# A change to a kernel

A Trainium2 kernel in raw Bass. Each change is traced through the code before it is run; then its result is given, and at the end why.

## The inputs

From the reference program:

~~~python
kernel_name = 'mk_gnn_preln_d1_gnn_r8_7851a4'
~~~

The reference program's inputs, by name, type and shape:

~~~text
x: float32 [12500, 128]
src: int32 [200000]
dst: int32 [200000]
L0_gnn_Wl0: float32 [128, 256]
L0_gnn_bl0: float32 [256]
L0_gnn_Wr0: float32 [128, 256]
L0_gnn_g0: float32 [256]
L0_gnn_b0: float32 [256]
L0_gnn_Wl1: float32 [256, 256]
L0_gnn_bl1: float32 [256]
L0_gnn_Wr1: float32 [256, 256]
L0_gnn_g1: float32 [256]
L0_gnn_b1: float32 [256]
L0_gnn_Wl2: float32 [256, 128]
L0_gnn_bl2: float32 [128]
L0_gnn_Wr2: float32 [256, 128]
~~~

## The kernel

This version passes the check below. Parts that the changes do not touch are left out, as marked.

~~~python
import concourse.bass as bass
from concourse import mybir
from contextlib import ExitStack
P = 128
NODES = 12500
EDGES = 200000
IN_C, HID, OUT_C = 128, 256, 128
EPS = 1e-5
BLOCKS = -(-NODES // P)
PADDED = BLOCKS * P
LAST_ROWS = NODES - (BLOCKS - 1) * P
TILES = -(-EDGES // P)
WALK = TILES + BLOCKS - 1
KCH = -(-WALK // P)
STEPS = KCH * P
# ... lines 16 to 24 stand in the diff
TAB_ROWS = STEPS
PAD_EDGES = TAB_ROWS * P - EDGES
BUCKETS = BLOCKS + 1
NO_NODE = 1 << 20
CH = 2 * P
CHUNKS = PADDED // CH
DEPTH = 4
WIDE = 8
GROUPS = 3
OUT_PARTS = 7
LAST_COLS = NODES - (CHUNKS - 1) * CH
def gnn_kernel(nc, x, src, dst, Wl0, bl0, Wr0, g0, b0, Wl1, bl1, Wr1, g1, b1, Wl2, bl2, Wr2, out):
# ... lines 37 to 41 left out
    ds = bass.ds
    ctx = ExitStack()
    with ctx:
        def sb(name, shape, dt=f32):
            return ctx.enter_context(nc.sbuf_tensor(name, shape, dt))
        def sem(name):
            return ctx.enter_context(nc.semaphore(name))
        def dram(name, shape, dt=f32):
            return nc.dram_tensor(name, shape, dt, kind="Internal").ap()
# ... lines 51 to 56 stand in the diff
        big = sb("big", [P, 3, PADDED])
        ring = sb("ring", [P, PER_IT, HID])
        onehot = sb("onehot", [P, PER_IT, P])
        idx_all = sb("idx_all", [P, STEPS], i32)
        rel_all = sb("rel_all", [P, STEPS])
        node_row = sb("node_row", [1, STEPS], i32)
        idx_now = sb("idx_now", [P, 2, HALF], i32)
        w0 = sb("w0", [P, 2, HID])
        w1 = sb("w1", [P, 2, 2, HID])
        w2 = sb("w2", [P, 2, 2 * OUT_C])
        cols = sb("cols", [P, 6, 2])
        bl2_col = sb("bl2_col", [P, 1])
# ... lines 69 to 71 left out
        ones = sb("ones", [P, P])
# ... lines 73 to 76 left out
        degrees = sb("degrees", [P, BLOCKS])
        firsts = sb("firsts", [P, KCH], i32)
        firsts_f = sb("firsts_f", [P, KCH])
        ends = sb("ends", [P, BLOCKS - 1])
# ... lines 81 to 84 left out
        stats = sb("stats", [P, 2 * CHUNKS, 6])
        rstd = sb("rstd", [P, BLOCKS])
        bn_mv = sb("bn_mv", [P, 2, 2])
        bn_scale = sb("bn_scale", [P, 2])
        bn_shift = sb("bn_shift", [P, 2])
        bn_tmp = sb("bn_tmp", [P, 2])
        outside = sb("outside", [P, 1], i32)
# ... lines 92 to 97 stand in the diff
        rel_f = big[:, 2, 3 * STEPS:4 * STEPS]
        starts_below = big[:, 2, 4 * STEPS:4 * STEPS + KCH * (BLOCKS - 1)].rearrange("p (c b) -> p c b", c=KCH)
        below = big[:, 2, 6 * STEPS:6 * STEPS + KCH * (BLOCKS - 1)].rearrange("p (c b) -> p c b", c=KCH)
        inside = big[:, 2, 4 * STEPS:5 * STEPS]
        src_by_edge, dst_by_edge = (big[:, 0, k * STEPS:(k + 1) * STEPS].bitcast(i32) for k in range(2, 4))
        bucket_i = big[:, 0, 4 * STEPS:5 * STEPS].bitcast(i32)
        bucket = big[:, 0, 5 * STEPS:6 * STEPS]
        sort_area = big[:, 0, 6 * STEPS:6 * STEPS + 8 * P].rearrange("p (k n) -> p k n", n=P)
        in_bucket, counts, base, before, earlier, bucket_no = (sort_area[:, k, 0:BUCKETS] for k in range(6))
# ... lines 107 to 110 left out
        ln_area = ring[:, 0:2, :].rearrange("p a c -> p (a c)")
        mv = ln_area[:, 0:2 * BLOCKS].rearrange("p (b s) -> p b s", s=2)
        nbias = ln_area[:, 2 * BLOCKS:3 * BLOCKS]
        x_nat = big[:, 1, :].rearrange("p (b f) -> p b f", f=IN_C)
        ps = ctx.enter_context(nc.psum_tensor("ps", [P, 8, 512], f32))
# ... lines 116 to 142 left out
        s_edgeT = sem("s_edgeT")
        s_edges = sem("s_edges")
# ... lines 145 to 154 left out
        s_tables = sem("s_tables")
        s_zero = sem("s_zero")
        s_idx = sem("s_idx")
        s_half = sem("s_half")
        s_rows = [sem(f"s_rows{k}") for k in range(PER_IT // PART)]
        s_hot = sem("s_hot")
        s_sum = sem("s_sum")
        s_acc = sem("s_acc")
        s_late_idx = sem("s_late_idx")
# ... lines 164 to 176 left out
        s_z = sem("s_z")
        s_bnst = sem("s_bnst")
        s_bnvar = sem("s_bnvar")
        s_bnsd = sem("s_bnsd")
# ... lines 181 to 194 stand in the diff
        s_finT = sem("s_finT")
        s_res = sem("s_res")
        s_out = sem("s_out")
        def chunks_of(u, depth=DEPTH):
            return CHUNKS // depth + (1 if u < CHUNKS % depth else 0)
        def each_chunk(eng, body, depth=DEPTH, before=None):
            turns = CHUNKS // depth
            for g in range(GROUPS if before else 1):
                first, last = (g * turns // GROUPS, (g + 1) * turns // GROUPS) if before else (0, turns)
                if before:
                    before(g)
                if g == 0:
                    for u in range(depth):
                        body(u, u, 0)
                with eng.Fori(max(first, 1), last) as t:
                    for u in range(depth):
                        body(t * depth + u, u, t)
            body(CHUNKS - 1, 0, turns)
# ... lines 213 to 218 stand in the diff
        def last_chunk(n):
            return isinstance(n, int) and n == CHUNKS - 1
        def if_irregular(eng):
            eng.wait_ge(s_outside, 1)
            return eng.If(nc.values_load(outside[0:1, 0:1], engines=[eng.engine], min_val=0, max_val=STEPS * P) > 0)
        block = ctx.enter_context(nc.Block())
        @block.sync
        def _(sp):
# ... lines 227 to 235 left out
            for g in range(GROUPS):
                first, end = (2 * n for n in group(g))
                full = min(end, BLOCKS - 1)
                sp.dma_start(x_nat[:, first:full, :],
                             x[first * P:full * P, :].rearrange("(b p) f -> p b f", p=P)).then_inc(s_x[g], 16)
            sp.dma_start(x_nat[0:LAST_ROWS, BLOCKS - 1, :], x[(BLOCKS - 1) * P:NODES, :]).then_inc(s_x[GROUPS - 1], 16)
            with if_irregular(sp):
                flat = [tab.rearrange("t e -> (t e)") for tab in (src_tab, dst_tab)]
                full = PAD_EDGES // P
                left = PAD_EDGES - full * P
                for k, (tab, edges) in enumerate(zip(flat, (src, dst))):
                    sp.dma_start(tab[0:EDGES].rearrange("(a n) -> a n", a=16),
                                 edges.rearrange("(a n) -> a n", a=16)).then_inc(s_tabs, 16)
                    sp.dma_start(tab[EDGES:EDGES + full * P].rearrange("(a n) -> a n", n=P),
                                 pads[0:full, k, :]).then_inc(s_tabs, 16)
# ... lines 251 to 253 left out
                with nc.allow_non_contiguous_dma(reason="only for edges that come unsorted"):
                    for tab, to in ((src_tab, src_by_edge), (dst_tab, dst_by_edge)):
                        sp.dma_start(to, tab[0:TAB_ROWS, :].rearrange("t e -> e t")).then_inc(s_by_edge, 16)
# ... lines 257 to 265 left out
            def store_h0(n, u, t):
                sp.wait_ge(s_h0, (n + 1) * 2)
                sp.dma_start(tb0[:, ds(n * 2, 2), :],
                             h0_stage[:, u, :].rearrange("p (j f) -> p j f", j=2)).then_inc(s_h0_out[u], 16)
            each_chunk(sp, store_h0, WIDE)
            for u in range(WIDE):
                sp.wait_ge(s_h0_out[u], 16 * chunks_of(u, WIDE))
            sp.sem_inc(s_tables, 1)
            sp.wait_ge(s_summed, 1)
            sp.dma_start(degree_dram.rearrange("(a n) -> a n", a=1), big[0:1, 2, :]).then_inc(s_degree_out, 16)
            sp.wait_ge(s_degree_out, 16)
            sp.dma_start(degrees[:, :], degree_dram.rearrange("(p j) -> p j", j=BLOCKS)).then_inc(s_degree, 16)
            sp.wait_ge(s_inv, 1)
            sp.dma_start(inverse_dram.rearrange("(p j) -> p j", j=BLOCKS), degrees[:, :]).then_inc(s_inv_out, 16)
            sp.wait_ge(s_inv_out, 16)
            for g in range(GROUPS):
                first, end = (CH * n for n in group(g))
# ... lines 283 to 312 stand in the diff
                sp.wait_ge(s_res, end // 2)
                full = min(end, BLOCKS - 1)
                sp.dma_start(out[first * P:full * P, :].rearrange("(b p) f -> p b f", p=P),
                             x_nat[:, first:full, :]).then_inc(s_out, 16)
            sp.dma_start(out[body_rows:NODES, :], x_nat[0:LAST_ROWS, BLOCKS - 1, :]).then_inc(s_out, 16)
            sp.wait_ge(s_out, 16 * (OUT_PARTS + 1))
        @block.gpsimd
        def _(pool):
# ... lines 321 to 324 left out
            pool.memset(x_nat[:, BLOCKS - 1, :], 0.0).then_inc(s_pads, 1)
# ... lines 326 to 328 left out
            pool.iota(block_end[:, :], [[P, BLOCKS - 1]], base=P, channel_multiplier=0, **f).then_inc(s_const, 1)
            pool.iota(block_no[:, :], [[1, BLOCKS - 1]], base=0, channel_multiplier=0, **f).then_inc(s_const, 1)
            pool.iota(step_no[:, :], [[P, KCH]], base=0, channel_multiplier=1, **f).then_inc(s_const, 1)
            pool.memset(ones[:, :], 1.0).then_inc(s_const, 1)
            with if_irregular(pool):
                with pool.Fori(0, TAB_ROWS) as t:
                    pool.wait_ge(s_place, t + 1)
                    pool.sem_inc(s_begin, 1)
                    for k, tab in enumerate((src_tab, dst_tab)):
# ... lines 338 to 342 left out
                pool.sem_inc(s_order, 1)
# ... lines 344 to 349 left out
                        ).then_inc(s_nat, 16)
            pool.wait_ge(s_edges, 2)
            pool.memset(big[:, 2, :], 0.0).then_inc(s_zero, 1)
# ... lines 353 to 369 stand in the diff
                            out=ring[:, 0, 0:width], out_offset=None, in_=table[layer][:, :],
                            in_offset=bass.IndirectOffsetOnAxis(ap=idx_now[:, 0, 0:1].bitcast(u32), axis=0),
                        ).then_inc(s_late_rows, 16)
        @block.scalar
        def _(act):
            for k, w in enumerate((Wl0, Wr0)):
                act.dma_start(w0[:, k, :], w).then_inc(s_weights, 16)
            for k, w in enumerate((Wl1, Wr1)):
                act.dma_start(w1[:, k], w.rearrange("(k p) n -> p k n", p=P)).then_inc(s_weights, 16)
            for k, w in enumerate((Wl2, Wr2)):
                act.dma_start(w2[:, :, k * OUT_C:(k + 1) * OUT_C],
                              w.rearrange("(k p) n -> p k n", p=P)).then_inc(s_weights, 16)
            with nc.allow_non_contiguous_dma(reason="vectors over the features"):
                for k, v in enumerate((bl0, g0, b0, bl1, g1, b1)):
                    act.dma_start(cols[:, k, :], v.rearrange("(m p) -> p m", p=P)).then_inc(s_weights, 16)
                act.dma_start(bl2_col[:, :], bl2.rearrange("(p a) -> p a", a=1)).then_inc(s_weights, 16)
            def group_sd(g):
                first, end = (2 * n for n in group(g))
                act.wait_ge(s_var, g + 1)
                nc.scalar.activation(rstd[:, first:end], rstd[:, first:end], ACT.Sqrt).then_inc(s_sd, 1)
                act.wait_ge(s_lncoef, g + 1)
            def normalise(n, u, t):
                wait(act, s_h0T, n - (WIDE - 1))
                wait(act, s_h0_out[u], t * 16)
                blocks, biases, scales = (a[:, ds(n * 2, 2)] for a in (x_nat, nbias, rstd))
                for j in range(2):
                    nc.scalar.activation(h0_stage[:, u, j * P:(j + 1) * P], blocks[:, j, :], ACT.Relu,
                                         bias=biases[:, j:j + 1], scale=scales[:, j:j + 1]).then_inc(s_h0, 1)
# ... lines 398 to 407 stand in the diff
            def evacuate_z(n, u, t):
                act.wait_ge(s_zmm, n + 1)
                z = big[:, 0:2, ds(n * CH, CH)]
                for m in range(2):
                    nc.scalar.activation(z[:, m, :], ps[:, u, m * CH:(m + 1) * CH], ACT.Identity,
                                         bias=cols[:, 0, m:m + 1]).then_inc(s_z, 1)
            each_chunk(act, evacuate_z, WIDE)
# ... lines 415 to 418 left out
            def relu_chunk(n, u, staged):
                z = big[:, 0:2, ds(n * CH, CH)]
                for m in range(2):
# ... lines 422 to 435 stand in the diff
            act.wait_ge(s_pmm, CHUNKS)
            stage_indices(2)
            act.wait_ge(s_summed, 3)
            def stage_result(n, u, t):
                wait(act, s_finT, n - (DEPTH - 1))
                nc.scalar.activation(h_stage[:, u, 0, :], big[:, 0, ds(n * CH, CH)], ACT.Copy).then_inc(s_fin, 1)
            each_chunk(act, stage_result)
        @block.tensor
        def _(pe):
            pe.sem_inc(s_sum, 2)
            pe.wait_ge(s_const, 6)
            pe.wait_ge(s_insides, 1)
            nc.tensor.matmul(ps[:, 0, 0:1], ones[:, :], inside_sum, start=True, stop=True).then_inc(s_total, 1)
            with if_irregular(pe):
                with pe.Fori(0, TAB_ROWS) as t:
                    pe.wait_ge(s_onehot, t + 1)
                    nc.tensor.matmul(ps[:, 0, 0:BUCKETS], ones[:, :], in_bucket, start=True, stop=True).then_inc(s_tally, 1)
                with pe.Fori(TAB_ROWS, 2 * TAB_ROWS) as t:
                    pe.wait_ge(s_onehot, t + 1)
                    nc.tensor.matmul(ps[:, 0, 0:BUCKETS], ones[:, :], in_bucket, start=True, stop=True)
                    nc.tensor.matmul(ps[:, 1, 0:BUCKETS], is_before, in_bucket, start=True, stop=True).then_inc(s_tally, 1)
                pe.wait_ge(s_cmp, KCH)
                for c in range(KCH):
                    last = nc.tensor.matmul(ps[:, 0, 0:BLOCKS - 1], ones[:, :], starts_below[:, c, :],
                                            start=(c == 0), stop=(c == KCH - 1))
                last.then_inc(s_counts, 1)
            pe.wait_ge(s_natf, 1)
            pe.wait_ge(s_outside, 1)
            for k, nat in enumerate((src_f, rel_f)):
                for c in range(KCH):
                    last = nc.tensor.transpose(ps[:, 4 * k + c // 4, (c % 4) * P:(c % 4 + 1) * P],
                                               nat[:, c * P:(c + 1) * P], ident[:, :])
                last.then_inc(s_edgeT, 1)
            def transpose_h0(n, u, t):
                pe.wait_ge(s_h0, (n + 1) * 2)
                wait(pe, s_h0ev, n - (WIDE - 1))
                for j in range(2):
                    last = nc.tensor.transpose(ps[:, u, j * P:(j + 1) * P], h0_stage[:, u, j * P:(j + 1) * P],
                                               ident[:, :])
                last.then_inc(s_h0T, 1)
            pe.wait_ge(s_edges, 2)
# ... lines 477 to 490 stand in the diff
                                                        start=True, stop=True)
                                continue
# ... lines 493 to 501 stand in the diff
                        second = ones[:, :] if layer == 0 else ring[:, 0, P:2 * P]
                        nc.tensor.matmul(ps[:, 0, P:2 * P], second, onehot[:, 0, :], start=True,
                                         stop=True).then_inc(s_late_sum, 1)
            sum_edges(0)
            pe.wait_ge(s_weights, 16 * 13)
            def z_mean_part(n, u):
                pe.wait_ge(s_mean, n + 1)
                for m in range(2):
                    last = nc.tensor.matmul(ps[:, u, m * CH:(m + 1) * CH], w0[:, 0, m * P:(m + 1) * P],
                                            big[:, 1, ds(n * CH, CH)], start=False, stop=True, skip_group_check=True)
                last.then_inc(s_zmm, 1)
            def z_chunk(n, u, t):
                wait(pe, s_z, (n - (WIDE - 1)) * 2)
                for m in range(2):
                    nc.tensor.matmul(ps[:, u, m * CH:(m + 1) * CH], w0[:, 1, m * P:(m + 1) * P],
                                     big[:, 0, ds(n * CH, CH)], start=(m == 0), stop=False, skip_group_check=True)
                if not isinstance(n, int) or n >= Z_LAG:
                    z_mean_part(n - Z_LAG, (u - Z_LAG) % WIDE)
            Z_LAG = 6
            pe.wait_ge(s_summed, 1)
            each_chunk(pe, z_chunk, WIDE)
# ... lines 523 to 529 stand in the diff
                    for k in range(2):
# ... lines 531 to 559 stand in the diff
                wait(pe, s_res, n - (DEPTH - 1))
                for j in range(2):
                    last = nc.tensor.transpose(ps[:, u, j * P:(j + 1) * P], h_stage[:, u, 0, j * P:(j + 1) * P],
                                               ident[:, :])
                last.then_inc(s_finT, 1)
            each_chunk(pe, transpose_result)
        @block.vector
        def _(dve):
            V = nc.vector
            done = {s_dve: 0, s_sort: 0}
            def link(ins, s=s_dve):
                done[s] += 1
# ... lines 572 to 577 stand in the diff
            dst_tiles = dst_nat.rearrange("p (c e) -> p c e", e=P)
            link(V.tensor_scalar(first_node[:, :], dst_tiles[:, :, 0], float(PADDED - P), None, ALU.min))
            def places_in_windows(last_one):
                for c in range(KCH):
# ... lines 582 to 586 left out
            link(V.scalar_tensor_tensor(out=inside, in0=rel_f, scalar=float(P), in1=inside, op0=ALU.is_lt, op1=ALU.mult))
            V.reduce_sum(inside_sum, inside, mybir.AxisListType.X).then_inc(s_insides, 1)
            dve.wait_ge(s_total, 1)
            V.tensor_scalar(outside[:, :], ps[:, 0, 0:1], -1.0, float(EDGES), ALU.mult, ALU.add).then_inc(s_outside, 1)
            with if_irregular(dve):
# ... lines 592 to 598 left out
                with dve.Fori(0, TAB_ROWS) as t:
                    V.tensor_scalar(in_bucket, bucket_no, bucket[:, ds(t, 1)], None, ALU.is_equal).then_inc(s_onehot, 1)
                    dve.wait_ge(s_tally, t + 1)
                    V.tensor_tensor(counts, counts, ps[:, 0, 0:BUCKETS], ALU.add).then_inc(s_tallied, 1)
# ... lines 603 to 605 left out
                with dve.Fori(TAB_ROWS, 2 * TAB_ROWS) as t:
# ... lines 607 to 609 left out
                    V.tensor_tensor(before, base, ps[:, 1, 0:BUCKETS], ALU.add).then_inc(s_tallied, 1)
                    dve.wait_ge(s_tallied, t * 4 - (4 * TAB_ROWS - TAB_ROWS - 1))
                    V.tensor_tensor(base, base, ps[:, 0, 0:BUCKETS], ALU.add)
                    V.tensor_tensor(earlier, before, in_bucket, ALU.mult).then_inc(s_tallied, 1)
# ... lines 614 to 620 left out
                    dve.sem_inc(s_place, 1)
# ... lines 622 to 628 left out
                link(V.tensor_scalar(ends[:, :], ps[:, 0, 0:BLOCKS - 1], 1.0, None, ALU.max), s_sort)
                link(V.tensor_tensor(ends[:, :], ends[:, :], block_no[:, :], ALU.add), s_sort)
                for c in range(KCH):
                    left = V.tensor_scalar(below[:, c, :], ends[:, :], step_no[:, c:c + 1], 0.0, ALU.is_le, ALU.add,
# ... lines 633 to 635 left out
                link(V.tensor_scalar(first_node[:, :], block_of[:, :], float(P), None, ALU.mult), s_sort)
                link(V.tensor_tensor(tile_no[:, :], step_no[:, :], block_of[:, :], ALU.subtract), s_sort)
                dve.sem_inc(s_ids, 1)
                dve.wait_ge(s_nat, 16 * 2 * KCH)
                places_in_windows(lambda ins: link(ins, s_sort))
            link(V.tensor_copy(first_node_i[:, :], first_node[:, :]))
# ... lines 642 to 651 stand in the diff
                def block_stats(into, blocks, count):
                    for j in range(count):
                        V.bn_stats(into[:, j, :], blocks[:, j, :]).then_inc(s_lnst, 1)
                with dve.Fori(first // DEPTH, end // DEPTH) as q:
                    block_stats(stats[:, ds(q * (2 * DEPTH), 2 * DEPTH), :], x_nat[:, ds(q * (2 * DEPTH), 2 * DEPTH), :],
                                2 * DEPTH)
                left = 2 * (end % DEPTH)
                block_stats(stats[:, 2 * end - left:2 * end, :], x_nat[:, 2 * end - left:2 * end, :], left)
                first, end = 2 * first, 2 * end
                dve.wait_ge(s_lnst, end)
                mean_g, half_diff, rstd_g, stats_g = mv[:, first:end, 0], mv[:, first:end, 1], rstd[:, first:end], stats[:, first:end]
                link(V.tensor_tensor(mean_g, stats_g[:, :, 1], stats_g[:, :, 4], ALU.add))
                link(V.tensor_scalar(mean_g, mean_g, 0.5, None, ALU.mult))
                link(V.tensor_tensor(half_diff, mean_g, stats_g[:, :, 4], ALU.subtract))
                link(V.tensor_tensor(half_diff, half_diff, half_diff, ALU.mult))
                link(V.tensor_tensor(rstd_g, stats_g[:, :, 2], stats_g[:, :, 5], ALU.add))
                link(V.scalar_tensor_tensor(out=rstd_g, in0=rstd_g, scalar=1.0 / IN_C, in1=half_diff,
                                            op0=ALU.mult, op1=ALU.add))
                V.tensor_scalar(rstd_g, rstd_g, EPS, None, ALU.add).then_inc(s_var, 1)
                dve.wait_ge(s_sd, g + 1)
                link(V.reciprocal(rstd_g, rstd_g))
                V.scalar_tensor_tensor(out=nbias[:, first:end], in0=mean_g, scalar=-1.0, in1=rstd_g,
                                       op0=ALU.mult, op1=ALU.mult).then_inc(s_lncoef, 1)
            def keep_h0T(n, u, t):
# ... lines 676 to 681 stand in the diff
                dve.wait_ge(s_h0, 2 * end)
                V.memset(big[:, 1, first * CH:end * CH], 0.0).then_inc(s_zero, 1)
            dve.wait_ge(s_node_row, 16)
# ... lines 685 to 705 stand in the diff
                    V.tensor_tensor(sums, sums, step[:, 0:P], ALU.add).then_inc(s_acc, 1)
                else:
                    first = 1 if layer == 0 else 0
                    sums = big[:, first:first + 2, ds(node, P)]
                    V.tensor_tensor(sums, sums, step.rearrange("p (m c) -> p m c", m=2), ALU.add).then_inc(s_acc, 1)
            def nodes_of(first, count):
                _, values = nc.values_load_multi_w_load_instructions(
                    node_row[0:1, ds(first, count)], engines=[mybir.EngineType.DVE],
                    min_val=0, max_val=PADDED - P,
# ... lines 715 to 741 stand in the diff
                            V.scalar_tensor_tensor(out=onehot[:, 0, :], in0=iota_row[:, :], scalar=rel,
                                                   in1=big[:, 2, ds(node, P)], op0=ALU.is_equal,
                                                   op1=ALU.mult).then_inc(s_late_hot, 1)
                        dve.wait_ge(s_late_sum, count)
                        sections, step = (slice(0, 1), ps[:, 0, 0:P]) if layer == 2 else \
                            (slice(1, 3) if layer == 0 else slice(0, 2), ps[:, 0, 0:2 * P])
                        sums = big[:, sections, ds(node, P)]
                        V.tensor_tensor(sums, sums, step.rearrange("p (m c) -> p m c", c=P), ALU.add).then_inc(s_late_acc, 1)
                        dve.wait_ge(s_late_acc, count)
                dve.sem_inc(s_summed, 1)
# ... lines 752 to 755 left out
            def chunk_stats(n):
                c = LAST_COLS if last_chunk(n) else CH
# ... lines 758 to 761 left out
            def mean_and_stats(n, u, t):
                both = big[:, 1:3, ds(n * CH, CH)]
                V.tensor_tensor(both[:, 0, :], both[:, 0, :], both[:, 1, :], ALU.mult).then_inc(s_mean, 1)
# ... lines 765 to 767 left out
            each_chunk(dve, mean_and_stats, WIDE, before=lambda g: dve.wait_ge(s_inv_all[g], 16))
            for n in range(CHUNKS - LAG, CHUNKS):
                dve.wait_ge(s_z, (n + 1) * 2)
                chunk_stats(n)
            def batch_norm(layer):
                dve.wait_ge(s_bnst, 2 * CHUNKS * (layer + 1))
# ... lines 774 to 776 left out
                V.tensor_scalar(bn_tmp[:, :], bn_mv[:, :, 1], EPS, None, ALU.add).then_inc(s_bnvar, 1)
                dve.wait_ge(s_bnsd, layer + 1)
                link(V.reciprocal(bn_tmp[:, :], bn_tmp[:, :]))
                link(V.tensor_tensor(bn_scale[:, :], bn_tmp[:, :], cols[:, 3 * layer + 1, :], ALU.mult))
                link(V.tensor_tensor(bn_tmp[:, :], bn_mv[:, :, 0], bn_scale[:, :], ALU.mult))
# ... lines 782 to 798 stand in the diff
            def keep_rows_2(n, u, t):
# ... lines 800 to 811 stand in the diff
                V.tensor_tensor(here, here, ps[:, u, 0:CH], ALU.add).then_inc(s_res, 1)
            each_chunk(dve, add_result)
_INS = ["x", "src", "dst", "L0_gnn_Wl0", "L0_gnn_bl0", "L0_gnn_Wr0", "L0_gnn_g0", "L0_gnn_b0", "L0_gnn_Wl1",
# ... lines 815 to 830 left out
~~~

## The check

Each version is built for the chip and then run in the instruction-level simulator with its race detector on. The run must end, and the outputs must be finite and agree with the reference within bounds. A version can fail by a data race, a semaphore race, a deadlock, NaN or inf, wrong values, a read of memory that it has not written, or a refusal by the build. The simulator fills memory that was never written with NaN and refuses most reads of bytes that still belong to an earlier tile.

## Change 1, to the kernel above

~~~diff
--- before.py
+++ after.py
@@ -16,9 +16,13 @@
 HALF = 8
 PER_IT = 2 * HALF
 PART = HALF // 2
-ITERS = -(-TILES // PER_IT)
-MAIN = ITERS * PER_IT
-LATE = STEPS - MAIN
+IN_TURN = (PER_IT, PER_IT - 1, PER_IT)
+ITERS = [-(-TILES // n) for n in IN_TURN]
+BASE = [sum(ITERS[:layer]) for layer in range(4)]
+MAIN = [n * t for n, t in zip(IN_TURN, ITERS)]
+LATE = [STEPS - m for m in MAIN]
+LATE_BASE = [sum(LATE[:layer]) for layer in range(3)]
+assert min(LATE) >= 0 and min(ITERS) >= BLOCKS
 FULL_C = TILES // P
 FULL_TILES = EDGES // P - FULL_C * P
 LEFT = EDGES % P
@@ -51,6 +55,7 @@
         src_tab = dram("src_tab", [TAB_ROWS, P], i32)
         dst_tab = dram("dst_tab", [TAB_ROWS, P], i32)
         node_dram = dram("node_dram", [STEPS], i32)
+        input_dram = [None, dram("input1", [CHUNKS, P, 2 * CH]), dram("input2", [CHUNKS, P, 2 * CH])]
         degree_dram = dram("degree_dram", [PADDED])
         inverse_dram = dram("inverse_dram", [PADDED])
         table = [dram("table0", [PADDED, IN_C]), dram("table1", [PADDED, HID]), dram("table2", [PADDED, OUT_C])]
@@ -92,6 +97,7 @@
         row_stage = ring[:, 0:2 * DEPTH, :].rearrange("p (u j) c -> p u j c", u=DEPTH)
         h0_stage = ring[:, 2 * DEPTH:4 * DEPTH, :]
         h_stage = ring[:, 2 * DEPTH:4 * DEPTH, :].rearrange("p (u j) c -> p u j c", u=DEPTH)
+        own_slot = [None, ring[:, PER_IT - 1, :].rearrange("p (k c) -> p k c", k=2), ring[:, PER_IT - 2:PER_IT, P:2 * P]]
         src_nat = big[:, 2, 0:STEPS].bitcast(i32)
         dst_nat = big[:, 2, STEPS:2 * STEPS].bitcast(i32)
         src_f = big[:, 2, 2 * STEPS:3 * STEPS]
@@ -181,14 +187,16 @@
         s_bn = sem("s_bn")
         s_h = sem("s_h")
         s_rowmm = sem("s_rowmm")
-        s_selfmm = sem("s_selfmm")
         s_rowev = sem("s_rowev")
-        s_selfev = sem("s_selfev")
+        s_bias = sem("s_bias")
+        s_input_out = [None] + [[sem(f"s_input{layer}_out{u}") for u in range(DEPTH)] for layer in (1, 2)]
+        s_own = sem("s_own")
+        s_own_acc = sem("s_own_acc")
         s_row_out = [sem(f"s_row_out{u}") for u in range(DEPTH)]
         s_h2 = sem("s_h2")
         s_pmm = sem("s_pmm")
         s_pev = sem("s_pev")
-        s_self2 = sem("s_self2")
+        s_bias2 = sem("s_bias2")
         s_p_out = [sem(f"s_p_out{u}") for u in range(DEPTH)]
         s_x_again = sem("s_x_again")
         s_fin = sem("s_fin")
@@ -213,6 +221,10 @@
         def group(g):
             turns = CHUNKS // WIDE
             return g * turns // GROUPS * WIDE, CHUNKS if g == GROUPS - 1 else (g + 1) * turns // GROUPS * WIDE
+        def in_half(layer, h):
+            return min(HALF, IN_TURN[layer] - h * HALF)
+        def half_free(layer, h, i):
+            return i * 2 + (2 * BASE[layer] + h + 1)
         def wait(eng, s, value):
             if not isinstance(value, int) or value > 0:
                 eng.wait_ge(s, value)
@@ -283,30 +295,38 @@
                 sp.dma_start(big[:, 2, first:end],
                              inverse_dram[first:end].rearrange("(a n) -> a n", a=1).to_broadcast([P, end - first])
                              ).then_inc(s_inv_all[g], 16)
-            tb1 = table[1].rearrange("(b p) f -> p b f", p=P)
-            def store_1(n, u, t):
-                sp.wait_ge(s_rowev, n + 1)
-                sp.dma_start(tb1[:, ds(n * 2, 2), :], row_stage[:, u]).then_inc(s_row_out[u], 16)
-            each_chunk(sp, store_1)
-            for u in range(DEPTH):
-                sp.wait_ge(s_row_out[u], 16 * chunks_of(u))
-            sp.sem_inc(s_tables, 1)
-            tb2 = table[2].rearrange("(b p) f -> p b f", p=P)
-            def store_2(n, u, t):
-                sp.wait_ge(s_pev, n + 1)
-                sp.dma_start(tb2[:, ds(n * 2, 2), :],
-                             row_stage[:, u, 0, :].rearrange("p (j f) -> p j f", j=2)).then_inc(s_p_out[u], 16)
-            each_chunk(sp, store_2)
-            for u in range(DEPTH):
-                sp.wait_ge(s_p_out[u], 16 * chunks_of(u))
-            sp.sem_inc(s_tables, 1)
             body_rows = (BLOCKS - 1) * P
-            for part in range(OUT_PARTS):
-                sp.wait_ge(s_sum, 2 + 2 * (2 * ITERS + 2 * (part + 1)))
-                first, end = (b * BLOCKS // OUT_PARTS for b in (part, part + 1))
-                full = min(end, BLOCKS - 1)
-                sp.dma_start(x_nat[:, first:full, :],
-                             x[first * P:full * P, :].rearrange("(b p) f -> p b f", p=P)).then_inc(s_x_again, 16)
+            def stores(layer, width, staged, rows_staged, rows_out):
+                to = table[layer].rearrange("(b p) f -> p b f", p=P)
+                def store(n, u, t):
+                    sp.wait_ge(staged, (n + 1) * 2)
+                    sp.dma_start(input_dram[layer][ds(n, 1)].rearrange("a p c -> p (a c)"),
+                                 h_stage[:, u].rearrange("p j c -> p (j c)")).then_inc(s_input_out[layer][u], 16)
+                    sp.wait_ge(rows_staged, n + 1)
+                    rows = row_stage[:, u] if width == CH else row_stage[:, u, 0, :].rearrange("p (j f) -> p j f", j=2)
+                    sp.dma_start(to[:, ds(n * 2, 2), :], rows).then_inc(rows_out[u], 16)
+                each_chunk(sp, store)
+                for u in range(DEPTH):
+                    sp.wait_ge(rows_out[u], 16 * chunks_of(u))
+                    sp.wait_ge(s_input_out[layer][u], 16 * chunks_of(u))
+                sp.sem_inc(s_tables, 1)
+            def load_own(layer, n, j):
+                sp.wait_ge(s_sum, half_free(layer, 1, n * 2 + j))
+                chunk = input_dram[layer][ds(n, 1)].rearrange("a p (k c) -> p (a k) c", k=2)
+                sp.dma_start(own_slot[layer], chunk[:, :, j * P:(j + 1) * P]).then_inc(s_own, 16)
+            stores(1, HID, s_h, s_rowev, s_row_out)
+            with sp.Fori(0, CHUNKS) as n:
+                for j in range(2):
+                    load_own(1, n, j)
+            stores(2, OUT_C, s_h2, s_pev, s_p_out)
+            with sp.Fori(0, CHUNKS - 1) as n:
+                for j in range(2):
+                    load_own(2, n, j)
+                sp.dma_start(x_nat[:, ds(n * 2, 2), :],
+                             x[ds(n * CH, CH), :].rearrange("(b p) f -> p b f", p=P)).then_inc(s_x_again, 16)
+            for j in range(2):
+                load_own(2, CHUNKS - 1, j)
+            sp.dma_start(x_nat[:, BLOCKS - 2, :], x[body_rows - P:body_rows, :]).then_inc(s_x_again, 16)
             sp.dma_start(x_nat[0:LAST_ROWS, BLOCKS - 1, :], x[body_rows:NODES, :]).then_inc(s_x_again, 16)
             for part in range(OUT_PARTS):
                 first, end = (b * BLOCKS // OUT_PARTS for b in (part, part + 1))
@@ -353,17 +373,17 @@
             for layer in range(3):
                 width = table[layer].shape[1]
                 pool.wait_ge(s_tables, layer + 1)
-                with pool.Fori(0, ITERS) as i:
+                with pool.Fori(0, ITERS[layer]) as i:
                     for h in range(2):
-                        pool.wait_ge(s_idx, i * 2 + (2 * ITERS * layer + h + 1))
+                        pool.wait_ge(s_idx, i * 2 + (2 * BASE[layer] + h + 1))
                         pool.sem_inc(s_half, 1)
-                        for j in range(HALF):
+                        for j in range(in_half(layer, h)):
                             pool.indirect_dma_start(
                                 out=ring[:, h * HALF + j, 0:width], out_offset=None, in_=table[layer][:, :],
                                 in_offset=bass.IndirectOffsetOnAxis(ap=idx_now[:, h, j:j + 1].bitcast(u32), axis=0),
                             ).then_inc(s_rows[(h * HALF + j) // PART], 16)
                 with if_irregular(pool):
-                    with pool.Fori(LATE * layer, LATE * (layer + 1)) as t:
+                    with pool.Fori(LATE_BASE[layer], LATE_BASE[layer] + LATE[layer]) as t:
                         pool.wait_ge(s_late_idx, t + 1)
                         pool.sem_inc(s_late_begin, 1)
                         pool.indirect_dma_start(
@@ -398,10 +418,11 @@
             each_chunk(act, normalise, WIDE, before=group_sd)
             act.wait_ge(s_h0T, CHUNKS)
             def stage_indices(layer):
-                with act.Fori(0, ITERS) as i:
+                with act.Fori(0, ITERS[layer]) as i:
                     for h in range(2):
-                        act.wait_ge(s_sum, i * 2 + (2 * ITERS * layer + h + 1))
-                        nc.scalar.activation(idx_now[:, h, :], idx_all[:, ds(i * PER_IT + h * HALF, HALF)],
+                        act.wait_ge(s_sum, half_free(layer, h, i))
+                        n = in_half(layer, h)
+                        nc.scalar.activation(idx_now[:, h, 0:n], idx_all[:, ds(i * IN_TURN[layer] + h * HALF, n)],
                                              ACT.Copy).then_inc(s_idx, 1)
             act.wait_ge(s_weights, 16 * 13)
             stage_indices(0)
@@ -422,14 +443,16 @@
                     nc.scalar.activation(h_stage[:, u, m, :], z[:, m, :], ACT.Relu,
                                          bias=bn_shift[:, m:m + 1], scale=bn_scale[:, m:m + 1]).then_inc(staged, 1)
             def relu_1(n, u, t):
-                wait(act, s_selfmm, n - (DEPTH - 1))
+                wait(act, s_rowmm, n - (DEPTH - 1))
+                wait(act, s_input_out[1][u], t * 16)
                 relu_chunk(n, u, s_h)
             batch_norm_sd(0)
             each_chunk(act, relu_1)
-            act.wait_ge(s_selfmm, CHUNKS)
+            act.wait_ge(s_rowmm, CHUNKS)
             stage_indices(1)
             def relu_2(n, u, t):
                 wait(act, s_pmm, n - (DEPTH - 1))
+                wait(act, s_input_out[2][u], t * 16)
                 relu_chunk(n, u, s_h2)
             batch_norm_sd(1)
             each_chunk(act, relu_2)
@@ -477,14 +500,17 @@
             each_chunk(pe, transpose_h0, WIDE)
             pe.wait_ge(s_h0ev, CHUNKS)
             def sum_edges(layer):
-                with pe.Fori(0, ITERS) as i:
+                def landed(part, i):
+                    count = [min(PART, IN_TURN[k] - part * PART) for k in range(3)]
+                    return i * (16 * count[layer]) + 16 * (count[layer] + sum(ITERS[k] * count[k] for k in range(layer)))
+                def turn(i, own):
                     for h in range(2):
-                        pe.wait_ge(s_hot, i * 2 + (2 * ITERS * layer + h + 1))
-                        pe.wait_ge(s_acc, i * PER_IT + (PER_IT * ITERS * layer + HALF * (h + 1)))
-                        for j in range(HALF):
+                        pe.wait_ge(s_hot, i * 2 + (2 * BASE[layer] + h + 1))
+                        pe.wait_ge(s_acc, i * PER_IT + (PER_IT * BASE[layer] + HALF * (h + 1)))
+                        for j in range(in_half(layer, h)):
                             k = h * HALF + j
                             if k % PART == 0:
-                                pe.wait_ge(s_rows[k // PART], i * (16 * PART) + 16 * PART * (ITERS * layer + 1))
+                                pe.wait_ge(s_rows[k // PART], landed(k // PART, i))
                             step = ps[:, k // 2, (k % 2) * 256:(k % 2) * 256 + 256]
                             if layer == 2:
                                 last = nc.tensor.matmul(step[:, 0:P], ring[:, k, 0:OUT_C], onehot[:, k, :],
@@ -493,9 +519,27 @@
                             second = ones[:, :] if layer == 0 else ring[:, k, P:2 * P]
                             nc.tensor.matmul(step[:, 0:P], ring[:, k, 0:P], onehot[:, k, :], start=True, stop=True)
                             last = nc.tensor.matmul(step[:, P:2 * P], second, onehot[:, k, :], start=True, stop=True)
+                        if h == 1 and own:
+                            pe.wait_ge(s_own, i * 16 + 16 * (BLOCKS * (layer - 1) + 1))
+                            to = ps[:, 7, 256:512]
+                            if layer == 1:
+                                for m in range(2):
+                                    for k in range(2):
+                                        last = nc.tensor.matmul(to[:, m * P:(m + 1) * P], w1[:, 1, k, m * P:(m + 1) * P],
+                                                                own_slot[1][:, k, :], start=(k == 0), stop=(k == 1))
+                            else:
+                                pe.wait_ge(s_own_acc, i + 1)
+                                for k in range(2):
+                                    last = nc.tensor.matmul(to[:, P:2 * P], w2[:, k, OUT_C:2 * OUT_C],
+                                                            own_slot[2][:, k, :], start=(k == 0), stop=(k == 1))
                         last.then_inc(s_sum, 1)
+                with pe.Fori(0, BLOCKS if layer else ITERS[0]) as i:
+                    turn(i, layer > 0)
+                if layer and ITERS[layer] > BLOCKS:
+                    with pe.Fori(BLOCKS, ITERS[layer]) as i:
+                        turn(i, False)
                 with if_irregular(pe):
-                    with pe.Fori(LATE * layer, LATE * (layer + 1)) as t:
+                    with pe.Fori(LATE_BASE[layer], LATE_BASE[layer] + LATE[layer]) as t:
                         pe.wait_ge(s_late_rows, t * 16 + 16)
                         pe.wait_ge(s_late_hot, t + 1)
                         nc.tensor.matmul(ps[:, 0, 0:P], ring[:, 0, 0:P], onehot[:, 0, :], start=True, stop=True)
@@ -523,7 +567,7 @@
             for n in range(CHUNKS - Z_LAG, CHUNKS):
                 z_mean_part(n, n % WIDE)
             pe.wait_ge(s_z, 2 * CHUNKS)
-            def rows_and_self(n, u, t):
+            def rows_1(n, u, t):
                 pe.wait_ge(s_h, (n + 1) * 2)
                 wait(pe, s_rowev, n - (DEPTH - 1))
                 for j in range(2):
@@ -531,29 +575,19 @@
                         last = nc.tensor.matmul(ps[:, u, j * HID:(j + 1) * HID], h_stage[:, u, k, j * P:(j + 1) * P],
                                                 w1[:, 0, k, :], start=(k == 0), stop=(k == 1))
                 last.then_inc(s_rowmm, 1)
-                wait(pe, s_selfev, (n - (DEPTH - 1)) * 2)
-                for m in range(2):
-                    for k in range(2):
-                        last = nc.tensor.matmul(ps[:, 4 + u, m * CH:(m + 1) * CH], w1[:, 1, k, m * P:(m + 1) * P],
-                                                h_stage[:, u, k, :], start=(k == 0), stop=(k == 1))
-                last.then_inc(s_selfmm, 1)
-            each_chunk(pe, rows_and_self)
+            each_chunk(pe, rows_1)
             pe.wait_ge(s_rowev, CHUNKS)
-            pe.wait_ge(s_selfev, 2 * CHUNKS)
             sum_edges(1)
             def rows_2(n, u, t):
                 pe.wait_ge(s_h2, (n + 1) * 2)
-                wait(pe, s_self2, n - (DEPTH - 1))
+                wait(pe, s_pev, n - (DEPTH - 1))
                 for j in range(2):
                     for k in range(2):
-                        nc.tensor.matmul(ps[:, u, j * OUT_C:(j + 1) * OUT_C], h_stage[:, u, k, j * P:(j + 1) * P],
-                                         w2[:, k, 0:OUT_C], start=(k == 0), stop=(k == 1))
-                for k in range(2):
-                    last = nc.tensor.matmul(ps[:, 4 + u, 0:CH], w2[:, k, OUT_C:2 * OUT_C], h_stage[:, u, k, :],
-                                            start=(k == 0), stop=(k == 1))
+                        last = nc.tensor.matmul(ps[:, u, j * OUT_C:(j + 1) * OUT_C], h_stage[:, u, k, j * P:(j + 1) * P],
+                                                w2[:, k, 0:OUT_C], start=(k == 0), stop=(k == 1))
                 last.then_inc(s_pmm, 1)
             each_chunk(pe, rows_2)
-            pe.wait_ge(s_self2, CHUNKS)
+            pe.wait_ge(s_pev, CHUNKS)
             sum_edges(2)
             def transpose_result(n, u, t):
                 pe.wait_ge(s_fin, n + 1)
@@ -572,6 +606,7 @@
                 ins.then_inc(s, 1)
                 dve.wait_ge(s, done[s])
             dve.sem_inc(s_acc, PER_IT)
+            dve.sem_inc(s_own_acc, 1)
             dve.wait_ge(s_const, 6)
             link(V.tensor_scalar(ident[:, :], iota_row[:, :], part_col[:, 0:1], None, ALU.is_equal))
             dve.wait_ge(s_dst, 48)
@@ -642,10 +677,6 @@
             dve.sem_inc(s_windows, 1)
             dve.wait_ge(s_src, 48)
             V.tensor_copy(src_f, src_nat).then_inc(s_natf, 1)
-            flat_ps = ps[:, :, :].rearrange("p a b -> p (a b)")
-            for k, to in enumerate((idx_all, rel_all)):
-                dve.wait_ge(s_edgeT, k + 1)
-                V.tensor_copy(to[:, :], flat_ps[:, k * 2048:k * 2048 + STEPS]).then_inc(s_edges, 1)
             def layer_norm(g):
                 dve.wait_ge(s_x[g], 32 if g == GROUPS - 1 else 16)
                 first, end = group(g)
@@ -676,6 +707,10 @@
                 dve.wait_ge(s_h0T, n + 1)
                 V.tensor_copy(big[:, 0, ds(n * CH, CH)], ps[:, u, 0:CH]).then_inc(s_h0ev, 1)
             layer_norm(0)
+            flat_ps = ps[:, :, :].rearrange("p a b -> p (a b)")
+            for k, to in enumerate((idx_all, rel_all)):
+                dve.wait_ge(s_edgeT, k + 1)
+                V.tensor_copy(to[:, :], flat_ps[:, k * 2048:k * 2048 + STEPS]).then_inc(s_edges, 1)
             each_chunk(dve, keep_h0T, WIDE, before=lambda g: layer_norm(g + 1) if g + 1 < GROUPS else None)
             for g in range(GROUPS):
                 first, end = group(g)
@@ -685,21 +720,21 @@
             dve.wait_ge(s_zero, GROUPS + 1)
             def hot(layer, i, h, j, node):
                 if j == 0:
-                    dve.wait_ge(s_sum, i * 2 + (2 * ITERS * layer + h + 1))
+                    dve.wait_ge(s_sum, half_free(layer, h, i))
                 k = h * HALF + j
-                rel = rel_all[:, ds(i * PER_IT + k, 1)]
+                rel = rel_all[:, ds(i * IN_TURN[layer] + k, 1)]
                 if layer == 0:
                     ins = V.tensor_scalar(onehot[:, k, :], iota_row[:, :], rel, None, ALU.is_equal)
                 else:
                     ins = V.scalar_tensor_tensor(out=onehot[:, k, :], in0=iota_row[:, :], scalar=rel,
                                                  in1=big[:, 2, ds(node, P)], op0=ALU.is_equal, op1=ALU.mult)
-                if j == HALF - 1:
+                if j == in_half(layer, h) - 1:
                     ins.then_inc(s_hot, 1)
             def accumulate(layer, i, h, j, node):
                 if j == 0:
-                    dve.wait_ge(s_sum, i * 2 + (2 * ITERS * layer + h + 3))
+                    dve.wait_ge(s_sum, half_free(layer, h, i) + 2)
                 k = h * HALF + j
-                dve.wait_ge(s_acc, i * PER_IT + (PER_IT * ITERS * layer + PER_IT + k))
+                dve.wait_ge(s_acc, i * PER_IT + (PER_IT * BASE[layer] + PER_IT + k))
                 step = ps[:, k // 2, (k % 2) * 256:(k % 2) * 256 + 256]
                 if layer == 2:
                     sums = big[:, 0, ds(node, P)]
@@ -715,27 +750,46 @@
                     skip_runtime_bounds_check_because="a window starts at a node or a block, and at most at PADDED - P")
                 return values
             def sum_edges(layer):
-                nodes = nodes_of(0, PER_IT)
+                n = IN_TURN[layer]
+                def hots(i, h, nodes):
+                    for j in range(in_half(layer, h)):
+                        hot(layer, i, h, j, nodes[h * HALF + j])
+                def turn(i, own, last=False):
+                    nodes = nodes_of(i * n, n if last else 2 * n)
+                    for h in range(2):
+                        for j in range(in_half(layer, h)):
+                            accumulate(layer, i, h, j, nodes[h * HALF + j])
+                            if not last:
+                                hot(layer, i + 1, h, j, nodes[n + h * HALF + j])
+                    if own:
+                        dve.wait_ge(s_acc, i * PER_IT + (PER_IT * BASE[layer] + PER_IT + n))
+                        part = ps[:, 7, 256:512]
+                        if layer == 1:
+                            sums = big[:, 0:2, ds(i * P, P)]
+                            V.tensor_tensor(sums, sums, part.rearrange("p (m c) -> p m c", m=2), ALU.add).then_inc(s_acc, 1)
+                        else:
+                            sums = big[:, 0, ds(i * P, P)]
+                            V.tensor_tensor(sums, sums, part[:, P:2 * P], ALU.add).then_inc(s_own_acc, 1)
+                            dve.wait_ge(s_own_acc, i + 2)
+                    elif n < PER_IT:
+                        dve.sem_inc(s_acc, PER_IT - n)
+                nodes = nodes_of(0, n)
                 for h in range(2):
-                    for j in range(HALF):
-                        hot(layer, 0, h, j, nodes[h * HALF + j])
-                with dve.Fori(0, ITERS - 1) as i:
-                    nodes = nodes_of(i * PER_IT, 2 * PER_IT)
-                    for h in range(2):
-                        for j in range(HALF):
-                            accumulate(layer, i, h, j, nodes[h * HALF + j])
-                            hot(layer, i + 1, h, j, nodes[PER_IT + h * HALF + j])
-                nodes = nodes_of(MAIN - PER_IT, PER_IT)
-                for h in range(2):
-                    for j in range(HALF):
-                        accumulate(layer, ITERS - 1, h, j, nodes[h * HALF + j])
-                dve.wait_ge(s_acc, PER_IT + PER_IT * ITERS * (layer + 1))
+                    hots(0, h, nodes)
+                turns = ITERS[layer]
+                with dve.Fori(0, min(BLOCKS, turns - 1)) as i:
+                    turn(i, layer > 0)
+                if turns - 1 > BLOCKS:
+                    with dve.Fori(BLOCKS, turns - 1) as i:
+                        turn(i, False)
+                turn(turns - 1, layer > 0 and turns == BLOCKS, last=True)
+                dve.wait_ge(s_acc, PER_IT + PER_IT * BASE[layer + 1])
                 with if_irregular(dve):
-                    with dve.Fori(0, LATE) as t:
-                        node = nodes_of(t + MAIN, 1)[0]
-                        count = t + (LATE * layer + 1)
-                        V.tensor_copy(idx_now[:, 0, 0:1], idx_all[:, ds(t + MAIN, 1)]).then_inc(s_late_idx, 1)
-                        rel = rel_all[:, ds(t + MAIN, 1)]
+                    with dve.Fori(0, LATE[layer]) as t:
+                        node = nodes_of(t + MAIN[layer], 1)[0]
+                        count = t + (LATE_BASE[layer] + 1)
+                        V.tensor_copy(idx_now[:, 0, 0:1], idx_all[:, ds(t + MAIN[layer], 1)]).then_inc(s_late_idx, 1)
+                        rel = rel_all[:, ds(t + MAIN[layer], 1)]
                         if layer == 0:
                             V.tensor_scalar(onehot[:, 0, :], iota_row[:, :], rel, None, ALU.is_equal).then_inc(s_late_hot, 1)
                         else:
@@ -782,17 +836,18 @@
                 V.tensor_tensor(bn_shift[:, :], cols[:, 3 * layer + 2, :], bn_tmp[:, :], ALU.subtract).then_inc(s_bn, 1)
             dve.wait_ge(s_weights, 16 * 13)
             batch_norm(0)
+            def put_bias(n, m, bias, done):
+                V.tensor_scalar(big[:, m, ds(n * CH, CH)].rearrange("p (j c) -> p j c", j=2),
+                                ones[:, :].rearrange("p (a c) -> p a c", a=1).to_broadcast([P, 2, P]), bias, None,
+                                ALU.mult).then_inc(done, 1)
             def keep_rows_1(n, u, t):
                 dve.wait_ge(s_rowmm, n + 1)
                 wait(dve, s_row_out[u], t * 16)
                 V.tensor_copy(row_stage[:, u].rearrange("p j c -> p (j c)"), ps[:, u, :]).then_inc(s_rowev, 1)
-                dve.wait_ge(s_selfmm, n + 1)
-                own = big[:, 0:2, ds(n * CH, CH)]
                 for m in range(2):
-                    V.tensor_scalar(own[:, m, :], ps[:, 4 + u, m * CH:(m + 1) * CH], cols[:, 3, m:m + 1],
-                                    None, ALU.add).then_inc(s_selfev, 1)
+                    put_bias(n, m, cols[:, 3, m:m + 1], s_bias)
             each_chunk(dve, keep_rows_1)
-            dve.wait_ge(s_selfev, 2 * CHUNKS)
+            dve.wait_ge(s_bias, 2 * CHUNKS)
             sum_edges(1)
             each_chunk(dve, lambda n, u, t: chunk_stats(n))
             batch_norm(1)
@@ -800,12 +855,11 @@
                 dve.wait_ge(s_pmm, n + 1)
                 wait(dve, s_p_out[u], t * 16)
                 V.tensor_copy(row_stage[:, u, 0, :], ps[:, u, 0:CH]).then_inc(s_pev, 1)
-                V.tensor_scalar(big[:, 0, ds(n * CH, CH)], ps[:, 4 + u, 0:CH], bl2_col[:, 0:1], None,
-                                ALU.add).then_inc(s_self2, 1)
+                put_bias(n, 0, bl2_col[:, 0:1], s_bias2)
             each_chunk(dve, keep_rows_2)
-            dve.wait_ge(s_self2, CHUNKS)
+            dve.wait_ge(s_bias2, CHUNKS)
             sum_edges(2)
-            dve.wait_ge(s_x_again, 16 * (OUT_PARTS + 1))
+            dve.wait_ge(s_x_again, 16 * (CHUNKS + 1))
             def add_result(n, u, t):
                 dve.wait_ge(s_finT, n + 1)
                 here = big[:, 1, ds(n * CH, CH)]
~~~

### Trace

**1. Inventory, in diff order.**
- Constants: IN_TURN (16, 15, 16); per-layer ITERS, BASE, MAIN, LATE, LATE_BASE.
- DRAM `input1`, `input2`; `own_slot` views in `ring`.
- Semaphores: self ones removed; `s_bias`, `s_bias2`, `s_input_out`, `s_own`, `s_own_acc` added. Helpers `in_half`, `half_free`.
- SP: `stores` also saves h_stage; `load_own`; x reload moved into the layer 2 loop.
- Pool and Act: new counts; relu waits `s_rowmm` and `s_input_out`.
- PE: `landed`, own matmuls in bank 7, self matmuls removed from the rows phases.
- DVE: edge evacuation moved behind `layer_norm(0)`; `turn` with the own addition; `put_bias`; x wait 16*(CHUNKS+1).

**2. Constants.** BLOCKS = 98, TILES = 1563, KCH = 13, STEPS = 1664, CHUNKS = 49. ITERS = [98, 105, 98], BASE = [0, 98, 203, 301], MAIN = [1568, 1575, 1568], LATE = [96, 89, 96], LATE_BASE = [0, 96, 185]. The assertion holds. Layer 1 now runs steps 1568 to 1574 in the main loop. Do they have contents? `V.tensor_copy(to[:, :], flat_ps[...STEPS])` fills all 1664 columns; the pad values are set in left-out lines, which also served steps 1563 to 1567. `nodes_of(103*15, 30)` ends at 1575, inside `node_row`.

**3. Stores and staging.** `h_stage` slot u is read by PE and by the input DMA. Relu of chunk 4 waits `s_rowmm` >= 1 and `s_input_out[1][0]` >= 16; chunk 48 (u=0, t=12) waits 45 and 192. Both readers are covered. SP waits `s_h` then `s_rowev`; DVE's `s_row_out[u]` wait refers to the chunk four earlier, which SP has issued, so no cycle forms. After the stores SP waits for every `rows_out` and `s_input_out` before `s_tables`, so gathers into slots 8 to 14 and the own load into slot 15 follow all reads of the staging.

**4. Removed waits.** `s_selfmm` guarded h_stage and `s_selfev` guarded banks 4 to 7; those matmuls are gone. `s_rowmm` and `s_rowev` cover the remaining rows, `s_pev` those of layer 2. `put_bias` writes big[:, m] of chunk n after `s_rowmm` n+1, which needs `s_h` 2(n+1), so Act has read z. Its broadcast input `ones` was set under `s_const`, and `cols[:, 3, ...]` is bl1. The final `s_bias` 98 and `s_bias2` 49 match the increments.

**5. Own loads.** Block i = 2n+j needs `s_sum` >= 2i+2*BASE+2. PE's count starts at 2 and gains 2 per turn, so this value is reached when turn i-1 is finished, own matmuls included. Only one own DMA is therefore in flight, and PE's wait is 16(i+1) in layer 1 and 16(98+i+1) in layer 2: the last are 1568 and 3136. Each is a full completion, as the Trainium skill's DMA page requires. Shapes: chunk [128, 2, 128] into slot 15 viewed as [128, 2, 128], or into ring[:, 14:16, 128:256]. Layer 2 gathers write only columns 0:128, so the bytes are disjoint.

**6. Row counts.** Part 3 of layer 1 has 3 gathers. `landed(3, 0)` in layer 1 is 16*(3 + 98*4) = 6320; prior 6272 plus 48 agrees. In layer 2, turn 0: 16*(4 + 392 + 315) = 11376, which is 6272+5040+64. The counts agree.

**7. s_acc in layer 1.** It starts at 16. Turn 0 of layer 1 adds 15 plus one own. The own addition waits 16*98+16+15, so all fifteen have landed before it touches the same `big` columns. PE's turn 1, half 1 waits 16+16*98+16, own included. In turns 98 to 104 the line `dve.sem_inc(s_acc, PER_IT - n)` follows accumulate 14 without a wait. Can it satisfy something early? Any order gives at least 14 before it, and the waits that follow ask for the full 16; none asks for 15 in such a turn. Final wait 16+16*203 = 3264 equals the total.

**8. s_own_acc in layer 2.** It starts at 1; PE turn i waits i+1; DVE afterwards waits i+2. The last turn is 97 with `turns == BLOCKS`, so own is True; the end value is 99. The addition waits for all 16 accumulates first, and the next accumulate follows the wait on i+2. Values close.

**9. PSUM bits.** Layer 1 uses bank 7 columns 0:256 for k=14 and 256:512 for own. Each own group runs k=0 start then k=1 before the next group opens. Layer 2's own is columns 384:512, k=15 columns 256:384. Every earlier group in the bank has ended, so the cleared bits harm nothing.

**10. Bank 7 between engines, layer 2.** Is DVE's own read of turn i-1 ordered before PE's k=14 and k=15 of turn i? PE's half 1 waits `s_hot`, `s_acc` and rows; the hot and the 16 accumulates precede the own addition, and `s_own_acc` is waited only before the own matmuls. So nothing orders those accesses to the same bank. The bytes are different: 0:128 and 256:384 against 384:512. The skill's PSUM page says a different address in the same bank and quadrant still collides when simultaneous. PE must first run k=8 to 13, six fp32 matmuls in banks 4 to 6, while DVE needs only one short wait and then a 128-column addition. Overlap is unlikely on the expected schedule, yet no wait excludes it. This remains open.

**11. x reload.** SP reaches it after waiting `s_h2` and `s_pev` for all chunks, so Act has finished with big[:, 1]; layer 2 touches sections 0 and 2 only. Issues: 48 + 1 + 1 = 50, matching 16*(CHUNKS+1). Blocks 0 to 95, 96 and 97 are all covered.

**12. Moved evacuation.** `layer_norm(0)` needs x, Act's sqrt and the ring's first slots, none depending on `s_edges`. PE, Pool and the later index readers still follow `s_edges` 2. `layer_norm(0)` touches no PSUM and no section 2, so the transposes stay intact.

**13. Act, Pool and hots.** `half_free` for turn i, half h is the completion of turn i-1, half h, which frees idx_now, onehot and ring slots. Of half 1, idx_now[:, 1, 0:7] is all that Pool reads in layer 1. SBUF gains no tensor.

**14. Weighing.** Counts, shapes and bytes close. The riskiest access is DVE's layer 2 own read of bank 7: its bytes are protected by `pe.wait_ge(s_own_acc, i + 1)`, and the neighbouring columns only by six earlier matmuls. The forecast is a pass; a reported bank conflict there is the main alternative.

Verdict before the run: it passes the check (chance of passing: 70 in 100).

### Result

The version failed with a data race.

~~~text
PsumBankConflict: PSUM bank conflict (core 0): PE WRITE(ps) and the earlier DVE READ(ps) both use PSUM bank 7, partitions 0-31, and nothing orders them: the earlier instruction is DVE instruction #7139 and engine PE is only synchronized with DVE instructions through #7138.
Prior Instruction I-7639 : DVE TensorTensor out=[dt.float32@big_set:R[DVE_tmp_7644][[37632, 128], [1, 128]]] in=[dt.float32@big_set:R[DVE_tmp_7644][[37632, 128], [1, 128]], dt.float32@ps_set+3968:[[4096, 128], [1, 128]]] op=AluOpType.add  update:S[s_own_acc]++1
Current Instruction I-3235 :  PE Matmult out=[dt.float32@ps_set+3584:[[4096, 128], [1, 128]]] in=[dt.float32@onehot_set+1792:[[2048, 128], [1, 128]], dt.float32@ring_set+3584:[[4096, 128], [1, 128]]] start_tensor_calc=True stop_tensor_calc=True tile_size=(128, 128) tile_position=(0, 0) 
~~~

## Trying a fix

Step 10 found this fault: PE's write at `ps_set+3584` is k=14, and DVE's read at 3968, #7139 with `s_own_acc` ++1, is layer 2's own addition. The repair moves `pe.wait_ge(s_own_acc, i + 1)` before PE's first bank 7 write; layer 1's `s_acc` count already covers its own read.

~~~diff
--- before.py
+++ after.py
@@ -512,4 +512,6 @@
                             if k % PART == 0:
                                 pe.wait_ge(s_rows[k // PART], landed(k // PART, i))
+                            if layer == 2 and own and k == PER_IT - 2:
+                                pe.wait_ge(s_own_acc, i + 1)
                             step = ps[:, k // 2, (k % 2) * 256:(k % 2) * 256 + 256]
                             if layer == 2:
@@ -529,5 +531,4 @@
                                                                 own_slot[1][:, k, :], start=(k == 0), stop=(k == 1))
                             else:
-                                pe.wait_ge(s_own_acc, i + 1)
                                 for k in range(2):
                                     last = nc.tensor.matmul(to[:, P:2 * P], w2[:, k, OUT_C:2 * OUT_C],
~~~

Before k=14 of turn i, PE now waits for the own addition of turn i-1, so k=14, k=15 and the own matmuls all follow that read. The addition needs only PE's finished turn i-1, so no cycle forms, and turn 0 is served by the initial increment. Every count stays as it was. The remaining risk is a second fault later in layer 2, in the x reload or the closing phase, that the first stop hid. Chance of passing: 88 in 100.

The patched version passed the check.

The run passes, so the order that the message missed is now there and no second fault shows in this check; the patched version was not run on a chip. The patch cures the fault. It gives up the overlap of the own addition with k=14 and k=15, while k=8 to 13 may still overlap it. Because the wait depends on `own`, a layer 2 with more turns than BLOCKS would need it in the following turn too; here both are 98.

## Why change 1 failed

The deciding rule is the message's: two engines' accesses to one PSUM bank and partitions need an order. The Trainium skill's PSUM page agrees: two engines at once in one bank and quadrant collide even at different columns, with wrong reads and an error. Before the change, DVE's reads of bank 7 within `sum_edges` were all accumulates, and the `s_acc` wait covered them. A chip would be harmed whenever the two overlap.

The trace in hindsight. Step 10 found the exact pair and the missing order, "nothing orders those accesses to the same bank", and left it open. The error is in step 14, which weighed it as a pass, leaning on "six earlier matmuls". Matmuls and a probable schedule are elapsed time, not a wait, and the race detector asks for an order.

Step 14 also rested on bytes guarded by `pe.wait_ge(s_own_acc, i + 1)`. In the changed version that line guards only columns 384:512, while the rule that step 10 cites goes by bank and quadrant. The position of that wait, after `for j in range(in_half(layer, h))`, was enough to forecast the conflict. In the patched version it stands ahead of k=14.

The recounted totals 6320, 11376, 3264 and 99 are right, and step 9's accumulation groups do end before the next begins.

To carry over. When a change puts a new accumulator into spare columns of a PSUM bank that is still in use, check that semaphores order each read of it against every access that a different engine makes to that bank in the same 32-partition quadrant, not only against the writes to the same columns; intervening matmuls are not an order.
